# A change to a kernel

A Trainium2 kernel in raw Bass. Each change is traced through the code before it is run; then its result is given, and at the end why.

## The inputs

From the reference program:

~~~python
kernel_name = 'mk_gnn_preln_d1_gnn_r8_719f78'
~~~

The reference program's inputs, by name, type and shape:

~~~text
x: float32 [12500, 128]
src: int32 [212500]
dst: int32 [212500]
edge_attr_128: float32 [212500, 128]
edge_weight1: float32 [212500, 1]
L0_gnn_Wq: float32 [128, 128]
L0_gnn_bq: float32 [128]
L0_gnn_Wk: float32 [128, 128]
L0_gnn_bk: float32 [128]
L0_gnn_Wv: float32 [128, 128]
L0_gnn_bv: float32 [128]
L0_gnn_Wo: float32 [128, 128]
L0_gnn_bo: float32 [128]
L0_gnn_lam: float32 []
~~~

## The kernel

This version passes the check below. Parts that the changes do not touch are left out, as marked.

~~~python
import itertools
from contextlib import ExitStack
import concourse.bass as bass
from concourse import mybir
ALU = mybir.AluOpType
ACT = mybir.ActivationFunctionType
AX_X = mybir.AxisListType.X
F32 = mybir.dt.float32
I32 = mybir.dt.int32
BF16 = mybir.dt.bfloat16
P = 128
N, E, F = 12500, 212500, 128
H, D = 8, 16
SCALE = 1.0 / D ** 0.5
EPS = 1e-5
SLOPE = 0.1
NT = -(-N // P)
NPAD = P * NT
HALF = NT // 14
NSTEP = NT // HALF
NCH = -(-E // (P * P))
T = NCH * P
EPAD = P * T
SUP = 16
NSUP = P // SUP
GRP = 4
NG = SUP // GRP
QUAD = 4
RING = 2 * NG
RST = 4
A = 3
CH = A * H
W1 = P + 1
ROW = 3 * CH
BIG = 2.0 ** 100
NN = NT + 1
NCOL = NCH * NSUP
NQUAD = NCOL // QUAD
NGRP = NCOL * NG
LB = 11
NB = NN // LB
TINY = 2.0 ** -63
assert NCOL >= NN and NB * LB == NN and NB % 2 and NCOL % QUAD == 0 and SUP * H == P
def need(eng, sem, n):
    if not isinstance(n, int) or n > 0:
        eng.wait_ge(sem, n)
def gnn_kernel(nc, x, idx, dst_rows, dst_prev, dst_first, tile_first, ea, dist, wqvT, bqv, wkT, bk, woT, bo, lam,
               ident_in, iota_in, ramp_in, node_in, heads_in, out):
    q_tab = nc.dram_tensor("q_tab", (NPAD + P, F), F32, kind="Internal").ap()
    near_tab = nc.dram_tensor("near_tab", (NSUP, NCH, SUP, P), BF16, kind="Internal").ap()
    v_tab = nc.dram_tensor("v_tab", (NPAD, F), F32, kind="Internal").ap()
    pa_tab = nc.dram_tensor("pa_tab", (P, NCH, (A + 1) * W1), F32, kind="Internal").ap()
    state = nc.dram_tensor("state", (EPAD, ROW), F32, kind="Internal").ap()
# ... lines 54 to 58 left out
    with ExitStack() as ctx:
        def sb(name, shape, dt=F32):
            return ctx.enter_context(nc.sbuf_tensor(name, shape, dt))
        def sem(name):
            return ctx.enter_context(nc.semaphore(name))
# ... lines 64 to 84 left out
        def count(dve, m):
            dve.wait_ge(rows_in[m % 2], 16 * LB * (m // 2 + 1))
            need(dve, rows_used, m)
            nc.vector.tensor_tensor(le[:, :, :], rows_i[:, m % 2, :].rearrange("p (l i) -> p l i", i=P),
                                    nid[:, m * LB:(m + 1) * LB].unsqueeze(2).to_broadcast([P, LB, P]), ALU.is_le
                                    ).then_inc(le_ready, 1)
            dve.wait_ge(le_ready, m + 1)
            nc.vector.tensor_reduce(cnt[:, m * LB:(m + 1) * LB], le[:, :, :], AX_X, ALU.add).then_inc(rows_used, 1)
# ... lines 93 to 95 left out
def node_pass(nc, env):
# ... lines 97 to 104 left out
    NLOAD = 9
    PARTS = (range(0, HALF // 2 + 1), range(HALF // 2 + 1, HALF))
    with ExitStack() as ctx:
        def sb(name, shape, dt=F32):
            return ctx.enter_context(nc.sbuf_tensor(name, shape, dt))
        def psum(name, shape):
            return ctx.enter_context(nc.psum_tensor(name, shape, F32))
        def sem(name):
            return ctx.enter_context(nc.semaphore(name))
        xs = sb("xs", [P, NT, F])
# ... lines 115 to 123 left out
        hT_ps = psum("hT_ps", [P, 2, 8, P])
# ... lines 125 to 131 left out
        ones = sb("ones", [P, NN], BF16)
# ... lines 133 to 155 left out
        def by_chunk(tile):
            return tile.rearrange("p (c i) -> p c i", i=P)
# ... lines 158 to 194 left out
        def _(sp):
            def load(k, b):
                need(sp, stat_step, k - 1)
                sp.dma_start(xs[:, bass.ds(k * HALF, HALF), :].rearrange("p t f -> p (t f)"),
                             x_v[:, bass.ds(k * HALF * F, HALF * F)]).then_inc(x_in[b], 16)
            def store(k, b):
                sp.wait_ge(qv_copied, 2 * k + 2)
                sp.dma_start(q_v[:, bass.ds(k * HALF * F, HALF * F)], qs[:, b, :, :]).then_inc(q_out[b], 16)
                sp.dma_start(v_v[:, bass.ds(k * HALF * F, HALF * F)], vs[:, b, :, :]).then_inc(q_out[b], 16)
            sp.dma_start(first_i[:, :], dst_first.rearrange("o (p c) -> (o p) c", c=NCH)).then_inc(first_in, 16)
            sp.dma_start(ramp[:, :], env["ramp_in"].to_broadcast([P, P])).then_inc(first_in, 16)
            load(0, 0)
            sp.dma_start(dst_i[:, 0, :], dst_rows.rearrange("(p c) i -> p (c i)", p=P)).then_inc(dst_in, 16)
            load(1, 1)
            load(2, 0)
            load(3, 1)
            sp.dma_start(dst_i[:, 1, :], dst_prev).then_inc(prev_in, 16)
            sp.dma_start(dist_sb[:, :], env["dist"]).then_inc(dist_in, 16)
            load(4, 0)
            for q in range(QUAD):
                sp.dma_start(idx_sb[:, q, :], idx[q]).then_inc(idx_in[q], 16)
            sp.dma_start(bases[:, :], env["tile_first"]).then_inc(bases_in, 16)
            with sp.Fori(0, NSTEP // 2 - 3) as w:
                for b in range(2):
                    load(2 * w + 5 + b, 1 - b)
                    store(2 * w + b, b)
            load(NSTEP - 1, 1)
            for k in range(NSTEP - 6, NSTEP):
                store(k, k % 2)
            sp.wait_ge(zeros_ready, 1)
            sp.dma_start(q_tab[NPAD:NPAD + P, :], zeros[:, :]).then_inc(zeros_out, 16)
            sp.wait_ge(near_ready, 1)
            for a in range(NSUP):
                sp.dma_start(near_tab.rearrange("a c m i -> a m c i")[a], near[a * SUP:(a + 1) * SUP, :, :]
                             ).then_inc(near_out, 16)
            sp.wait_ge(pa_ready, 3)
            for a in range(A - 1):
                sp.dma_start(pa_tab[:, :, a * W1:(a + 1) * W1], pa[:, :, 0, :]).then_inc(pa_out, 16)
            sp.dma_start(pa_tab[:, :, (A - 1) * W1:], pa[:, :, :, :].rearrange("p c k i -> p c (k i)")
                         ).then_inc(pa_out, 16)
            sp.wait_ge(near_out, 16 * NSUP)
            sp.wait_ge(pa_out, 16 * A)
            sp.wait_ge(zeros_out, 16)
            for b in range(2):
                sp.wait_ge(q_out[b], 32 * (NSTEP // 2))
            sp.wait_ge(consts, 16 * NLOAD)
            sp.wait_ge(bases_in, 16)
        @block.scalar
        def _(act):
            act.dma_start(ident[:, :], env["ident_in"]).then_inc(consts, 16)
            act.dma_start(wqv_sb[:, :], env["wqvT"]).then_inc(consts, 16)
            act.dma_start(bqv_sb[:, :], env["bqv"].to_broadcast([P, 2 * F])).then_inc(consts, 16)
            act.dma_start(lam_sb[:, :], env["lam"].to_broadcast([P, 1])).then_inc(consts, 16)
            act.dma_start(nid[:, :], env["iota_in"]).then_inc(consts, 16)
            act.dma_start(wk_sb[:, :], env["wkT"]).then_inc(consts, 16)
            act.dma_start(bk_col[:, :], env["bk"]).then_inc(consts, 16)
            act.dma_start(heads[:, :, :].rearrange("p g m -> p (g m)"), env["heads_in"]).then_inc(consts, 16)
            act.dma_start(node_col[:, :], env["node_in"]).then_inc(consts, 16)
            def spread(k, b):
                act.wait_ge(mv_ready, k + 1)
                nc.scalar.activation(sd[:, bass.ds(k * HALF, HALF)], mv[:, b, :, 1], ACT.Sqrt,
                                     bias=eps_sb[:, 0:1]).then_inc(sd_ready, 1)
            def norm_relu(k, b):
                act.wait_ge(nmr_ready, k + 1)
                for j in range(HALF):
                    n = bass.ds(k * HALF + j, 1)
                    h = nc.scalar.activation(hb[:, b, j, :], xs[:, n, :].rearrange("p o f -> p (o f)"), ACT.Relu,
                                             bias=nmr[:, n], scale=rstd[:, n])
                h.then_inc(h_ready, 1)
            def copy_turned(k, b):
                act.wait_ge(hT_ready, k + 1)
                need(act, qv_ready, 2 * k - 2)
                nc.scalar.copy(hT[:, b, :, :], hT_ps[:, b, 0:HALF, :]).then_inc(hT_copied, 1)
            act.wait_ge(made, 1)
            spread(0, 0)
            spread(1, 1)
            norm_relu(0, 0)
            spread(2, 0)
            norm_relu(1, 1)
            copy_turned(0, 0)
            spread(3, 1)
            norm_relu(2, 0)
            with act.Fori(1, NSTEP // 2 - 1) as w:
                copy_turned(2 * w - 1, 1)
                spread(2 * w + 2, 0)
                norm_relu(2 * w + 1, 1)
                copy_turned(2 * w, 0)
                spread(2 * w + 3, 1)
                norm_relu(2 * w + 2, 0)
            copy_turned(NSTEP - 3, 1)
            norm_relu(NSTEP - 1, 1)
            copy_turned(NSTEP - 2, 0)
            copy_turned(NSTEP - 1, 1)
            act.wait_ge(clipped_ready, 1)
            nc.scalar.activation(clipped[:, :], clipped[:, :], ACT.Ln).then_inc(ln_ready, 1)
            act.wait_ge(ln_ready, 1)
            nc.scalar.activation(power[:, :], clipped[:, :], ACT.Exp, scale=lam_sb[:, 0:1]).then_inc(power_ready, 1)
        @block.tensor
        def _(pe):
            def turn(k, b):
                pe.wait_ge(h_ready, k + 1)
                need(pe, hT_copied, k - 1)
                for j in range(HALF):
                    t = nc.tensor.transpose(hT_ps[:, b, j, :], hb[:, b, j, :], ident[:, :])
                t.then_inc(hT_ready, 1)
            def project(k, b):
                pe.wait_ge(hT_copied, k + 1)
                for part, tiles in enumerate(PARTS):
                    need(pe, qv_copied, 2 * k - 1 + part)
                    for j in tiles:
                        m = nc.tensor.matmul(qv_ps[:, j, :], hT[:, b, j, :], wqv_sb[:, :], start=True, stop=True)
                    m.then_inc(qv_ready, 1)
            pe.wait_ge(marks_ready, 4)
            for c in range(NCH):
                nc.tensor.matmul(tiles_ps, at_row[:, c, :], under_col[:, c, :], start=c == 0, stop=False)
            for c in range(NCH):
                m = nc.tensor.matmul(tiles_ps, over_row[:, c, :], ones[:, :], start=False, stop=c == NCH - 1)
            m.then_inc(tiles_counted, 1)
            pe.wait_ge(consts, 16 * NLOAD)
            turn(0, 0)
            pe.wait_ge(tiles_ready, 2)
            turn(1, 1)
            project(0, 0)
            with pe.Fori(1, NSTEP // 2) as w:
                turn(2 * w, 0)
                project(2 * w - 1, 1)
                turn(2 * w + 1, 1)
                project(2 * w, 0)
            project(NSTEP - 1, 1)
        @block.gpsimd
        def _(pool):
            def batch(m):
                pool.wait_ge(tiles_ready, 2)
                need(pool, rows_used, m - 1)
                pool.sem_inc(pool_turns, 1)
                for j in range(LB):
                    pool.indirect_dma_start(out=rows_i[:, m % 2, j * P:(j + 1) * P], out_offset=None, in_=dst_rows,
                                            in_offset=bass.IndirectOffsetOnAxis(
                                                ap=tile_i[:, m * LB + j:m * LB + j + 1], axis=0)
                                            ).then_inc(rows_in[m % 2], 16)
            nc.gpsimd.memset(pa[:, :, 0, 0:1], -BIG).then_inc(pa_ready, 1)
            nc.gpsimd.memset(pa[:, :, 1, 0:1], 0.0).then_inc(pa_ready, 1)
            for m in range(NB):
                batch(m)
        @block.vector
        def _(dve):
            nc.vector.memset(eps_sb[:, :], EPS).then_inc(made, 1)
            nc.vector.memset(zeros[:, :], 0.0).then_inc(zeros_ready, 1)
            nc.vector.memset(ones[:, :], 1.0).then_inc(marks_ready, 1)
            def mark_tiles():
                part, row, col = (first_f[:, k, :] for k in range(3))
                def against(n, tile):
                    return ramp[:, 0:n].unsqueeze(1).to_broadcast([P, NCH, n]), tile.unsqueeze(2).to_broadcast([P, NCH, n])
                dve.wait_ge(first_in, 32)
                nc.vector.tensor_copy(part, first_i[:, :]).then_inc(first_step, 1)
                dve.wait_ge(first_step, 1)
                nc.vector.tensor_scalar(row, part, 1.0 / NT, 0.5 / NT - 0.5, ALU.mult, ALU.add).then_inc(first_step, 1)
                dve.wait_ge(first_step, 2)
                nc.vector.tensor_copy(first_i[:, :], row).then_inc(first_step, 1)
# ... lines 354 to 362 left out
            def take_tiles():
                dve.wait_ge(tiles_counted, 1)
                nc.vector.tensor_scalar(tile_f[:, :], tiles_ps, -1.0, 0.0, ALU.add, ALU.max).then_inc(tiles_ready, 1)
                dve.wait_ge(tiles_ready, 1)
                nc.vector.tensor_copy(tile_i[:, :], tile_f[:, :]).then_inc(tiles_ready, 1)
            def normalise(k, b):
                dve.wait_ge(sd_ready, k + 1)
                n = bass.ds(k * HALF, HALF)
                nc.vector.reciprocal(rstd[:, n], sd[:, n]).then_inc(rstd_ready, 1)
                dve.wait_ge(rstd_ready, k + 1)
                nc.vector.scalar_tensor_tensor(out=nmr[:, n], in0=mv[:, b, :, 0], scalar=-1.0, in1=rstd[:, n],
                                               op0=ALU.mult, op1=ALU.mult).then_inc(nmr_ready, 1)
            def node_stats(k, w, b):
                dve.wait_ge(x_in[b], 16 * (w + 1))
                for j in range(HALF):
                    s = nc.vector.bn_stats(stats[:, b, j, :],
                                           xs[:, bass.ds(k * HALF + j, 1), :].rearrange("p o f -> p (o f)"))
                s.then_inc(stat_step, 1)
                dve.wait_ge(stat_step, k + 1)
                need(dve, nmr_ready, k - 1)
                dve.sem_inc(dve_turns, 1)
                for j in range(HALF):
                    a = nc.vector.bn_aggr(mv[:, b, j, :], stats[:, b, j, :])
                a.then_inc(mv_ready, 1)
            def take_qv(k, w, b):
                need(dve, q_out[b], 32 * w)
                for part, tiles in enumerate(PARTS):
                    dve.wait_ge(qv_ready, 2 * k + 1 + part)
                    j0, j1 = tiles[0], tiles[-1] + 1
                    for o, c0 in ((qs, 0), (vs, F)):
                        c = nc.vector.tensor_tensor(o[:, b, j0:j1, :], qv_ps[:, j0:j1, c0:c0 + F],
                                                    bqv_sb[:, None, c0:c0 + F].to_broadcast([P, j1 - j0, F]),
                                                    ALU.add)
                    c.then_inc(qv_copied, 1)
            def pair(w, ahead):
                for b in range(2):
                    k = 2 * w + b
                    if ahead > b:
                        node_stats(k + 3, w + 1 + b, 1 - b)
                    if ahead >= b:
                        normalise(k + 2, b)
                    take_qv(k, w, b)
            def marks():
# ... lines 406 to 409 left out
                dve.wait_ge(step, 3)
                nc.vector.tensor_scalar(pen, by_chunk(same[:, :]), -1.0, BIG, ALU.add, ALU.mult).then_inc(step, 1)
                nc.vector.tensor_tensor(mine[:, :], dst_i[:, 0, :], nfirst[:, 1:2].to_broadcast([P, T]), ALU.is_equal
                                        ).then_inc(step, 1)
# ... lines 414 to 417 left out
                nc.vector.tensor_scalar(nfirst[:, 2:3], nfirst[:, 0:1], float(T), -1.0, ALU.is_equal, ALU.add
                                        ).then_inc(step, 1)
                nc.vector.tensor_scalar(nfirst[:, 3:4], nfirst[:, 0:1], -1.0, None, ALU.add).then_inc(step, 1)
                dve.wait_ge(step, 9)
                nc.vector.scalar_tensor_tensor(out=whole_pen[:, :], in0=nfirst[:, 2:3], scalar=BIG, in1=cont_pen[:, :],
                                               op0=ALU.mult, op1=ALU.add).then_inc(step, 1)
                nc.vector.tensor_copy(at_i[:, 0:1], nfirst[:, 3:4]).then_inc(step, 1)
                dve.wait_ge(step, 11)
                nc.vector.tensor_scalar(at_i[:, 1:2], at_i[:, 0:1], P - 1, None, ALU.bitwise_and).then_inc(step, 1)
                dve.wait_ge(step, 12)
                nc.vector.tensor_copy(at_f[:, 0:1], at_i[:, 1:2]).then_inc(step, 1)
                dve.wait_ge(step, 13)
                nc.vector.tensor_tensor(at_f[:, 1:2], nfirst[:, 3:4], at_f[:, 0:1], ALU.subtract).then_inc(step, 1)
                nc.vector.scalar_tensor_tensor(out=at_f[:, 2:3], in0=at_f[:, 0:1], scalar=float(SUP),
                                               in1=nid[:, NCOL:NCOL + 1], op0=ALU.mult, op1=ALU.add).then_inc(step, 1)
                dve.wait_ge(step, 15)
                nc.vector.scalar_tensor_tensor(out=at_f[:, 0:1], in0=at_f[:, 1:2], scalar=float(P), in1=at_f[:, 2:3],
                                               op0=ALU.mult, op1=ALU.add).then_inc(step, 1)
                dve.wait_ge(step, 16)
                nc.vector.tensor_copy(fix_i[:, :], at_f[:, 0:1]).then_inc(step, 1)
                dve.wait_ge(dist_in, 16)
                nc.vector.tensor_scalar(clipped[:, :], dist_sb[:, :], TINY, None, ALU.max).then_inc(clipped_ready, 1)
                nc.vector.tensor_scalar(keep[:, :], dist_sb[:, :], TINY, lam0[:, 0:1], ALU.is_ge, ALU.max
                                        ).then_inc(step, 1)
# ... lines 442 to 451 left out
            dve.wait_ge(consts, 16 * NLOAD)
            nc.vector.tensor_scalar(lam0[:, :], lam_sb[:, :], 0.0, None, ALU.is_le).then_inc(step, 1)
            pair(0, 2)
            for w in range(1, NSTEP // 2):
# ... lines 456 to 460 left out
            dve.wait_ge(power_ready, 1)
            nc.vector.tensor_tensor(att, by_chunk(power[:, :]), by_chunk(keep[:, :]), ALU.mult).then_inc(pa_ready, 1)
            count(dve, NB - 3)
def edge_pass(nc, env):
# ... lines 465 to 471 left out
    with ExitStack() as ctx:
        def sb(name, shape, dt=F32):
            return ctx.enter_context(nc.sbuf_tensor(name, shape, dt))
        def psum(name, shape):
            return ctx.enter_context(nc.psum_tensor(name, shape, F32))
        def sem(name):
            return ctx.enter_context(nc.semaphore(name))
# ... lines 479 to 498 left out
        def part_of(at, k, n):
            return flat[:, at:at + k * n].rearrange("p (k n) -> p k n", k=k)
# ... lines 501 to 563 left out
        def over_units(eng, unit):
            for q in range(QUAD):
                unit(0, q)
            with eng.Fori(1, NQUAD - 1) as h:
                for q in range(QUAD):
                    unit(h, q)
            for q in range(QUAD):
                unit(NQUAD - 1, q)
        def exists(h, q, m):
            return not (isinstance(h, int) and not 0 <= NG * (QUAD * h + q) + m < NGRP)
        def slot(q, m):
            return (NG * q + m) % RING, (NG * q + m) // RING
        def scanned(h, q):
            return None if isinstance(h, int) and QUAD * h + q < 1 else QUAD * h + q - 1
        @block.sync
        def _(sp):
            def unit(h, q):
                u = QUAD * h + q
                if not isinstance(h, int) or h > 0:
                    sp.wait_ge(qs_turned, NG * (u - QUAD + 1))
                    sp.dma_start(idx_sb[:, q, :], idx[bass.ds(u, 1), :, :].rearrange("a p n -> (a p) n")
                                 ).then_inc(idx_in[q], 16)
                need(sp, onehot_ready, NG * (u - QUAD + 1))
                sp.dma_start(near_sb[:, q, :, :].rearrange("p m i -> p (m i)"),
                             near_tab[bass.ds(u % NSUP, 1), bass.ds(u // NSUP, 1), :, :].rearrange(
                                 "a c m i -> (a c) (m i)").to_broadcast([P, SUP * P])).then_inc(near_in[q], 16)
                need(sp, k_ready, NG * (u - QUAD + 1))
                sp.dma_start(ea_sb[:, q, :], ea[bass.ds(u, 1), :, :].rearrange("a p n -> (a p) n")
                             ).then_inc(ea_in[q], 16)
                for g in range(NG):
                    r, _ = slot(q, g)
                    _, base = nc.values_load_multi_w_load_instructions(
                        bases[0:1, bass.ds(u * SUP + g * GRP, GRP)], engines=(mybir.EngineType.SP,),
                        min_val=0, max_val=N, skip_runtime_bounds_check_because="dst is a node's number")
                    need(sp, qd_ready, NG * u + g - RING + 1)
                    for j in range(GRP):
                        sp.dma_start(window[:, r, j, :], q_tab[bass.ds(base[j], P), :]).then_inc(window_in[r], 16)
                need(sp, weighted_ready, u - QUAD + 1)
                sp.dma_start(pa_sb[:, q, :, :].rearrange("p k i -> p (k i)"),
                             pa_tab[bass.ds(u % NSUP * SUP, SUP), bass.ds(u // NSUP, 1), :].to_broadcast(
                                 [SUP, H, (A + 1) * W1])).then_inc(pa_in[q], 16)
            over_units(sp, unit)
            for b in range(2):
                sp.wait_ge(rows_out[b], 16 * (NCOL // 2))
            sp.dma_start(ends_rows[:, :, :].rearrange("p k c -> p (k c)"), state_u[NCOL - NSUP:NCOL, P - 1, :, :]
                         ).then_inc(ends_in, 16)
            sp.wait_ge(ends_in, 16)
        @block.gpsimd
        def _(pool):
            def unit(h, q):
                u = QUAD * h + q
                pool.wait_ge(idx_in[q], 16 * (h + 1))
                for g in range(NG):
                    r, _ = slot(q, g)
                    need(pool, qs_turned, NG * u + g - RING + 1)
                    pool.sem_inc(pool_turns, 1)
                    for j in range(GRP):
                        pool.indirect_dma_start(
                            out=qsrc[:, r, j, :], out_offset=None, in_=q_tab,
                            in_offset=bass.IndirectOffsetOnAxis(
                                ap=idx_sb[:, q, g * GRP + j:g * GRP + j + 1], axis=0)
                        ).then_inc(q_in[r], 16)
            over_units(pool, unit)
            for b in range(2):
                pool.wait_ge(rows_out[b], 16 * (NCOL // 2))
            pool.indirect_dma_start(out=fix[:, :, :].rearrange("p k c -> p (k c)"), out_offset=None, in_=state,
                                    in_offset=bass.IndirectOffsetOnAxis(ap=fix_i[:, 0:1], axis=0)
                                    ).then_inc(fix_in, 16)
            pool.wait_ge(fixed_ready, 1)
            pool.indirect_dma_start(out=state, out_offset=bass.IndirectOffsetOnAxis(ap=fix_i[:, 0:1], axis=0),
                                    in_=fixed[:, :, :].rearrange("p k c -> p (k c)"), in_offset=None
                                    ).then_inc(fix_out, 16)
            pool.wait_ge(fix_out, 16)
        @block.tensor
        def _(pe):
            def sums_of_heads(h, q, m):
                n = NG * (QUAD * h + q) + m
                g = m % NG
                pe.wait_ge(prods_ready, n + 1)
                if g == 0:
                    need(pe, logits_used, QUAD * h + q + m // NG)
                for j in range(GRP):
                    t = nc.tensor.matmul(lg_ps[2 * SUP * j:2 * SUP * (j + 1), :, 1:W1], heads[:, g, :],
                                         prod[:, m % 2, :, j * P:(j + 1) * P], start=g == 0, stop=g == NG - 1)
                t.then_inc(heads_summed, 1)
            def keys(h, q, m):
                n = NG * (QUAD * h + q) + m
                p, g = (q + m // NG) % QUAD, m % NG
                if g == 0:
                    pe.wait_ge(ea_in[p], 16 * (h + (q + m // NG) // QUAD + 1))
                need(pe, kd_ready, n - 1)
                nc.tensor.matmul(k_ps[:, m % 2, :], wk_sb[:, :], ea_sb[:, p, g * GRP * P:(g + 1) * GRP * P],
                                 start=True, stop=True).then_inc(k_ready, 1)
            def pick(h, q, m):
                n = NG * (QUAD * h + q) + m
                r, w = slot(q, m)
                pe.wait_ge(window_in[r], 16 * GRP * (2 * h + w + 1))
                need(pe, qd_copied, n)
                pe.wait_ge(onehot_ready, n + 1)
                for j in range(GRP):
                    at = slice(j * P, (j + 1) * P)
                    t = nc.tensor.matmul(qd_ps[:, at], window[:, r, j, :], onehot[:, m % 2, at], start=True, stop=True)
                t.then_inc(qd_ready, 1)
            def turn(h, q, m):
                n = NG * (QUAD * h + q) + m
                r, w = slot(q, m)
                need(pe, prods_ready, n - 1)
                pe.wait_ge(q_in[r], 16 * GRP * (2 * h + w + 1))
                for j in range(GRP):
                    t = nc.tensor.transpose(qs_ps[:, m % 2, j * P:(j + 1) * P], qsrc[:, r, j, :], ident[:, :])
                t.then_inc(qs_turned, 1)
            def turn_sums(v, b, k):
                if k == 0:
                    pe.wait_ge(max_copied, v + 1)
                else:
                    pe.wait_ge(sums_ready, v + 1)
                need(pe, rows_ready, 3 * v + k)
                for a in range(A):
                    t = nc.tensor.transpose(t_ps[:, a * P:(a + 1) * P], sums[:, b, k, a, 1:W1],
                                            ident[:, :])
                t.then_inc(sums_turned, 1)
            def unit(h, q):
                v = scanned(h, q)
                for g in range(NG):
                    if exists(h, q, g + 1):
                        turn(h, q, g + 1)
                    if g < 3 and v is not None and (not isinstance(v, int) or v > 0):
                        turn_sums(v - 1, q % 2, g)
                    if exists(h, q, g + 1):
                        pick(h, q, g + 1)
                        keys(h, q, g + 1)
                    if exists(h, q, g - 1):
                        sums_of_heads(h, q, g - 1)
# ... lines 697 to 717 left out
        def _(act):
            def take_k(h, q, m):
                n = NG * (QUAD * h + q) + m
                act.wait_ge(k_ready, n + 1)
                need(act, prods_ready, n - 1)
                nc.scalar.activation(kq[:, m % 2, 0, :], k_ps[:, m % 2, :], ACT.Identity, bias=bk_col[:, 0:1]
                                     ).then_inc(k_copied, 1)
            def take_qd(h, q, m):
                n = NG * (QUAD * h + q) + m
                act.wait_ge(qd_ready, n + 1)
                nc.scalar.copy(kq[:, m % 2, 1, :], qd_ps[:, :]).then_inc(qd_copied, 1)
            def seed(v):
                act.wait_ge(heads_summed, NG * (v + 1))
                need(act, held_ready, v - 1)
                nc.scalar.copy(lg_ps[:, :, 0], held[:, bass.ds(v % NSUP, 1), 0, :].rearrange("p s a -> p (s a)"))
                need(act, sums_ready, v)
                nc.scalar.copy(terms[:, 0:2, :, 0], held[:, bass.ds(v % NSUP, 1), 1:3, :].rearrange(
                    "p s k a -> p (s k) a")).then_inc(terms_ready, 1)
            def take_max(v, b):
                act.wait_ge(max_ready, v + 1)
                nc.scalar.copy(sums[:, b, 0, :, :], max_ps[:, :, :]).then_inc(max_copied, 1)
            def exps(v):
                act.wait_ge(diffs_ready, v + 1)
                nc.scalar.activation(terms[:, 0, :, 1:W1], diffs[:, 1, :, 1:W1], ACT.Exp, scale=SCALE)
                nc.scalar.activation(max_ps[:, :, :], diffs[:, 0, :, :], ACT.Exp, scale=SCALE).then_inc(exps_ready, 1)
            def take_rows(v, b, k):
                act.wait_ge(sums_turned, 3 * v + k + 1)
                if k == 0:
                    need(act, rows_out[b], 16 * (v // 2))
                nc.scalar.copy(rows[:, b, :, k * CH:(k + 1) * CH].rearrange("p r (a h) -> p a r h", a=A),
                               t_ps[:, 0:A * P].rearrange("p (a r h) -> p a r h", a=A, h=H)
                               ).then_inc(rows_ready, 1)
            def hold(v, b):
                nc.scalar.copy(held[:, bass.ds(v % NSUP, 1), :, :].rearrange("p s k a -> p (s k) a"),
                               sums[:, b, :, :, P]).then_inc(held_ready, 1)
            def store(v, b):
                act.wait_ge(rows_ready, 3 * (v + 1))
                act.dma_start(state_u[bass.ds(v, 1), :, :, :].rearrange("u p r k -> (u p) (r k)"),
                              rows[:, b, :, :].rearrange("p r k -> p (r k)")).then_inc(rows_out[b], 16)
            def finish_unit(v, b):
                take_rows(v, b, 2)
                hold(v, b)
                store(v, b)
# ... lines 761 to 796 left out
        def _(dve):
# ... lines 798 to 800 left out
            def pick_mask(h, q, m):
                n = NG * (QUAD * h + q) + m
                p, g = (q + m // NG) % QUAD, m % NG
                if g == 0:
                    dve.wait_ge(near_in[p], 16 * (h + (q + m // NG) // QUAD + 1))
                need(dve, qd_ready, n - 1)
                nc.vector.tensor_scalar(onehot[:, m % 2, :].rearrange("p (j i) -> p j i", j=GRP),
                                        near_sb[:, p, :, :].rearrange("p (j g) i -> p g j i", g=NG)[:, g, :, :],
                                        node_col[:, 0:1], None, ALU.is_equal, ALU.add, accum_out=picked[:, m % 2:m % 2 + 1]
                                        ).then_inc(onehot_ready, 1)
            def products(h, q, g):
                n = NG * (QUAD * h + q) + g
                dve.wait_ge(k_copied, n + 1)
                dve.wait_ge(qd_copied, n + 1)
                need(dve, heads_summed, n - 1)
                nc.vector.scalar_tensor_tensor(out=prod[:, g % 2, 2, :], in0=k_ps[:, g % 2, :], scalar=bk_col[:, 0:1],
                                               in1=kq[:, g % 2, 1, :], op0=ALU.add, op1=ALU.mult
                                               ).then_inc(kd_ready, 1)
                dve.wait_ge(qs_turned, n + 1)
                nc.vector.tensor_tensor(prod[:, g % 2, 0:2, :],
                                        qs_ps[:, g % 2, :].unsqueeze(1).to_broadcast([P, 2, GRP * P]),
                                        kq[:, g % 2, :, :], ALU.mult).then_inc(prods_ready, 1)
            def running_max(v, p, n, b):
                dve.wait_ge(terms_ready, v + 1)
# ... lines 825 to 840 left out
            def running_sums(v, p, b):
                dve.wait_ge(exps_ready, v + 1)
                nc.vector.tensor_tensor(terms[:, 1, :, 1:W1], terms[:, 0, :, 1:W1],
                                        pa_sb[:, p, A, 1:W1].unsqueeze(1).to_broadcast([P, A, P]), ALU.mult
                                        ).then_inc(weighted_ready, 1)
                dve.wait_ge(weighted_ready, v + 1)
                for k in (1, 2):
                    s = nc.vector.tensor_tensor_scan(sums[:, b, k, :, :].rearrange("p a i -> p (a i)"),
                                                     max_ps[:, :, :].rearrange("p a i -> p (a i)"),
                                                     terms[:, k - 1, :, :].rearrange("p a i -> p (a i)"), 0.0,
                                                     ALU.mult, ALU.add)
                s.then_inc(sums_ready, 1)
            def unit(h, q):
                v = scanned(h, q)
                p, n = (q - 1) % QUAD, h + (q + QUAD - 1) // QUAD
                for g in range(NG):
                    products(h, q, g)
                    if exists(h, q, g + 2):
                        pick_mask(h, q, g + 2)
                    if g == 0 and v is not None:
                        running_max(v, p, n, 1 - q % 2)
                    if g == 3 and v is not None:
                        running_sums(v, p, 1 - q % 2)
# ... lines 864 to 895 left out
            def join_fix():
                dve.wait_ge(join_step, 6)
                dve.wait_ge(fix_in, 16)
                nc.vector.tensor_tensor(best[:, :], carry[:, 0, :], fix[:, 0, :], ALU.max).then_inc(join_step, 1)
                dve.wait_ge(join_step, 7)
                nc.vector.tensor_tensor(cdiff[:, 0, :], carry[:, 0, :], best[:, :], ALU.subtract)
# ... lines 902 to 904 left out
                for k in range(2):
                    nc.vector.tensor_tensor(part[:, k, 0, :], carry[:, 1 + k, :], cfac[:, 0, :], ALU.mult)
                    m = nc.vector.tensor_tensor(part[:, k, 1, :], fix[:, 1 + k, :], cfac[:, 1, :], ALU.mult)
                m.then_inc(join_step, 1)
                dve.wait_ge(join_step, 8)
# ... lines 910 to 912 left out
            def place(m0, m1):
# ... lines 914 to 916 left out
                dve.wait_ge(step, 1)
                nc.vector.tensor_scalar(at, last_f[:, m0 + 1:m1 + 1], -1.0, 0.0, ALU.add, ALU.max
                                        ).then_inc(edge_step, 1)
                dve.wait_ge(edge_step, 1)
                nc.vector.tensor_copy(e_i, at).then_inc(edge_step, 1)
                dve.wait_ge(edge_step, 2)
                nc.vector.tensor_scalar(low_i, e_i, P - 1, None, ALU.bitwise_and).then_inc(edge_step, 1)
                dve.wait_ge(edge_step, 3)
                nc.vector.tensor_copy(low, low_i).then_inc(edge_step, 1)
                dve.wait_ge(edge_step, 4)
                nc.vector.tensor_tensor(tile, at, low, ALU.subtract).then_inc(edge_step, 1)
                dve.wait_ge(edge_step, 5)
                nc.vector.tensor_scalar(row, tile, 1.0 / (P * NCH), 0.5 / NCH - 0.5, ALU.mult, ALU.add
                                        ).then_inc(edge_step, 1)
                dve.wait_ge(edge_step, 6)
# ... lines 932 to 934 left out
                dve.wait_ge(edge_step, 8)
                nc.vector.scalar_tensor_tensor(out=left, in0=row, scalar=-float(T), in1=tile, op0=ALU.mult, op1=ALU.add
                                               ).then_inc(edge_step, 1)
                dve.wait_ge(edge_step, 9)
                nc.vector.tensor_scalar(over, left, float(T), None, ALU.is_ge).then_inc(edge_step, 1)
                dve.wait_ge(edge_step, 10)
                nc.vector.tensor_tensor(row, row, over, ALU.add).then_inc(edge_step, 1)
                nc.vector.scalar_tensor_tensor(out=left, in0=over, scalar=-float(T), in1=left, op0=ALU.mult,
                                               op1=ALU.add).then_inc(edge_step, 1)
                dve.wait_ge(edge_step, 12)
                nc.vector.tensor_copy(row_i, row).then_inc(edge_step, 1)
                dve.wait_ge(edge_step, 13)
                nc.vector.tensor_scalar(four_i, row_i, SUP - 1, None, ALU.bitwise_and).then_inc(edge_step, 1)
                dve.wait_ge(edge_step, 14)
                nc.vector.tensor_copy(four, four_i).then_inc(edge_step, 1)
                dve.wait_ge(edge_step, 15)
                nc.vector.tensor_tensor(sofar, left, row, ALU.add).then_inc(edge_step, 1)
                dve.wait_ge(edge_step, 16)
                nc.vector.tensor_tensor(sofar, sofar, four, ALU.subtract).then_inc(edge_step, 1)
                dve.wait_ge(edge_step, 17)
                nc.vector.scalar_tensor_tensor(out=four, in0=low, scalar=float(SUP), in1=four, op0=ALU.mult,
                                               op1=ALU.add).then_inc(edge_step, 1)
                dve.wait_ge(edge_step, 18)
                nc.vector.scalar_tensor_tensor(out=at, in0=sofar, scalar=float(P), in1=four, op0=ALU.mult, op1=ALU.add
                                               ).then_inc(edge_step, 1)
                dve.wait_ge(edge_step, 19)
                nc.vector.tensor_copy(last_i[:, m0 + 1:m1 + 1], at).then_inc(edge_step, 1)
            for m in range(NB - 2, NB):
                count(dve, m)
            dve.wait_ge(env["rows_used"], NB)
            nc.vector.scalar_tensor_tensor(out=last_f[:, :], in0=tile_f[:, :], scalar=float(P), in1=cnt[:, :],
                                           op0=ALU.mult, op1=ALU.add).then_inc(step, 1)
            dve.wait_ge(step, 1)
            nc.vector.tensor_tensor(has[:, :], last_f[:, 1:NN], last_f[:, 0:NT], ALU.is_gt)
            place(0, NT)
            pick_mask(0, 0, 0)
            pick_mask(0, 0, 1)
            over_units(dve, unit)
            running_max(NCOL - 1, QUAD - 1, NQUAD, 1)
            running_sums(NCOL - 1, QUAD - 1, 1)
            nc.vector.tensor_copy(pens[:, 0, :], whole_pen[:, 0:1].to_broadcast([P, CH])).then_inc(pens_ready, 1)
            nc.vector.tensor_copy(pens[:, 1, :], cont_pen[:, 0:1].to_broadcast([P, CH])).then_inc(pens_ready, 1)
            nc.vector.memset(open_[:, 0, 0:1], -BIG)
            nc.vector.memset(open_[:, 1:3, 0:1], 0.0)
            dve.wait_ge(heads_summed, NGRP)
            join_ends()
            join_fix()
def out_pass(nc, env):
    ident, last_i, has, state, x_v, v_v, out_v = (env[k] for k in (
        "ident", "last_i", "has", "state", "x_v", "v_v", "out_v"))
    with ExitStack() as ctx:
        def sb(name, shape, dt=F32):
            return ctx.enter_context(nc.sbuf_tensor(name, shape, dt))
        def psum(name, shape):
            return ctx.enter_context(nc.psum_tensor(name, shape, F32))
        def sem(name):
            return ctx.enter_context(nc.semaphore(name))
        wo_sb = sb("wo_sb", [P, F])
        bo_sb = sb("bo_sb", [P, F])
        xs = sb("xs2", [P, RST, HALF, F])
        vs = sb("vs2", [P, RST, HALF, F])
        st = sb("st", [P, RST, HALF, 3, CH])
        rden = sb("rden", [P, HALF, CH])
        ratio = sb("ratio", [P, HALF, CH])
        score = sb("score", [P, HALF, H])
        score_m = sb("score_m", [P, HALF, H])
        hv = sb("hv", [P, 2, HALF, F])
        hvT = sb("hvT", [P, 2, HALF, P])
        z = sb("z", [P, HALF, F])
        y = sb("y", [P, HALF, F])
        res = sb("res", [P, 2, HALF, F])
        hT_ps = psum("hT_ps2", [P, 2, 8, P])
        z_ps = psum("z_ps", [P, 2, 8, P])
        wo_in = sem("wo_in")
        in_sem = [sem(f"in{r}") for r in range(RST)]
        pool_turns = sem("pool_turns2")
        st_in = [sem(f"st_in{r}") for r in range(RST)]
        step = [sem(f"node_step{i}") for i in range(4)]
        hv_ready = sem("hv_ready")
        hvT_ready = sem("hvT_ready")
        hvT_copied = sem("hvT_copied")
        z_ready = sem("z_ready")
        z_step = sem("z_step")
        y_step = sem("y_step")
        res_ready = sem("res_ready")
        res_out = [sem("res_out0"), sem("res_out1")]
        block = ctx.enter_context(nc.Block())
        @block.sync
        def _(sp):
            sp.dma_start(wo_sb[:, :], env["woT"]).then_inc(wo_in, 16)
            sp.dma_start(bo_sb[:, :], env["bo"].to_broadcast([P, F])).then_inc(wo_in, 16)
            for k in range(NSTEP):
                r = k % RST
                need(sp, res_ready, k - RST + 1)
                sp.dma_start(vs[:, r, :, :], v_v[:, k * HALF * F:(k + 1) * HALF * F]).then_inc(in_sem[r], 16)
                sp.dma_start(xs[:, r, :, :], x_v[:, k * HALF * F:(k + 1) * HALF * F]).then_inc(in_sem[r], 16)
        @block.gpsimd
        def _(pool):
            for k in range(NSTEP):
                need(pool, step[1], k - RST + 1)
                pool.sem_inc(pool_turns, 1)
                for j in range(HALF):
                    at = k * HALF + j + 1
                    pool.indirect_dma_start(out=st[:, k % RST, j, :, :].rearrange("p k c -> p (k c)"), out_offset=None,
                                            in_=state,
                                            in_offset=bass.IndirectOffsetOnAxis(ap=last_i[:, at:at + 1], axis=0)
                                            ).then_inc(st_in[k % RST], 16)
        @block.tensor
        def _(pe):
            def turn(k, b):
                pe.wait_ge(hv_ready, k + 1)
                for j in range(HALF):
                    t = nc.tensor.transpose(hT_ps[:, b, j, :], hv[:, b, j, :], ident[:, :])
                t.then_inc(hvT_ready, 1)
            def project(k, b):
                pe.wait_ge(hvT_copied, k + 1)
                need(pe, z_step, k - 1)
                for j in range(HALF):
                    m = nc.tensor.matmul(z_ps[:, b, j, :], hvT[:, b, j, :], wo_sb[:, :], start=True, stop=True)
                m.then_inc(z_ready, 1)
            pe.wait_ge(wo_in, 32)
            turn(0, 0)
            project(0, 0)
            turn(1, 1)
            project(1, 1)
            with pe.Fori(1, NSTEP // 2) as w:
                for b in range(2):
                    turn(2 * w + b, b)
                    project(2 * w + b, b)
        @block.scalar
        def _(act):
            def copy(k, b):
                act.wait_ge(hvT_ready, k + 1)
                nc.scalar.copy(hvT[:, b, :, :], hT_ps[:, b, 0:HALF, :]).then_inc(hvT_copied, 1)
            def store(k, b):
                act.wait_ge(res_ready, k + 1)
                act.dma_start(out_v[:, bass.ds(k * HALF * F, HALF * F)], res[:, b, :, :]).then_inc(res_out[b], 16)
            copy(0, 0)
            copy(1, 1)
            store(0, 0)
            with act.Fori(1, NSTEP // 2) as w:
                copy(2 * w, 0)
                store(2 * w - 1, 1)
                copy(2 * w + 1, 1)
                store(2 * w, 0)
            store(NSTEP - 1, 1)
            for b in range(2):
                act.wait_ge(res_out[b], 16 * (NSTEP // 2))
        @block.vector
        def _(dve):
            def scores(k, w, b):
                r = k % RST
                dve.wait_ge(st_in[r], 16 * HALF * (k // RST + 1))
                nc.vector.reciprocal(rden[:, :, :], st[:, r, :, 1, :]).then_inc(step[0], 1)
                dve.wait_ge(step[0], k + 1)
                nc.vector.tensor_tensor(ratio[:, :, :], st[:, r, :, 2, :], rden[:, :, :], ALU.mult
                                        ).then_inc(step[1], 1)
                dve.wait_ge(step[1], k + 1)
                nc.vector.tensor_reduce(score[:, :, :], ratio[:, :, :].rearrange("p t (a h) -> p t h a", a=3), AX_X,
                                        ALU.add).then_inc(step[2], 1)
                dve.wait_ge(step[2], k + 1)
                nc.vector.tensor_tensor(score_m[:, :, :], score[:, :, :],
                                        has[:, bass.ds(k * HALF, HALF)].unsqueeze(2).to_broadcast([P, HALF, H]),
                                        ALU.mult).then_inc(step[3], 1)
                dve.wait_ge(step[3], k + 1)
                need(dve, hvT_ready, k - 1)
                dve.wait_ge(in_sem[r], 32 * (k // RST + 1))
                nc.vector.tensor_tensor(hv[:, b, :, :].rearrange("p t (h d) -> p (t h) d", h=H),
                                        vs[:, r, :, :].rearrange("p t (h d) -> p (t h) d", h=H),
                                        score_m[:, :, :].rearrange("p t h -> p (t h)").unsqueeze(2).to_broadcast(
                                            [P, HALF * H, D]),
                                        ALU.mult).then_inc(hv_ready, 1)
            def finish(k, w, b):
                dve.wait_ge(z_ready, k + 1)
                nc.vector.tensor_tensor(z[:, :, :], z_ps[:, b, 0:HALF, :],
                                        bo_sb[:, None, :].to_broadcast([P, HALF, F]), ALU.add).then_inc(z_step, 1)
                dve.wait_ge(z_step, k + 1)
                nc.vector.scalar_tensor_tensor(out=y[:, :, :], in0=z[:, :, :], scalar=SLOPE, in1=z[:, :, :],
                                               op0=ALU.mult, op1=ALU.max).then_inc(y_step, 1)
                dve.wait_ge(y_step, k + 1)
                need(dve, res_out[b], 16 * w)
                nc.vector.tensor_tensor(res[:, b, :, :], y[:, :, :], xs[:, k % RST, :, :], ALU.add).then_inc(res_ready, 1)
            dve.wait_ge(wo_in, 32)
            for k in range(NSTEP):
                scores(k, k // 2, k % 2)
                if k > 1:
                    finish(k - 2, (k - 2) // 2, k % 2)
            for k in range(NSTEP - 2, NSTEP):
                finish(k, k // 2, k % 2)
def kernel(**inputs):
    import ml_dtypes
    import numpy as np
    import concourse.bacc as bacc
    from concourse.bass_utils import run_bass_kernel_spmd
    def padded(a, rows, value):
        tail = np.full((rows - a.shape[0],) + a.shape[1:], value, a.dtype)
        return np.concatenate([a, tail])
    g = {k: np.asarray(v) for k, v in inputs.items()}
    src = padded(g["src"], EPAD, 0)
    dst = padded(g["dst"], EPAD, N)
    before = np.concatenate([np.full(1, -1, dst.dtype), dst[:-1]])
    at = np.arange(P)
    def by_unit(a):
        return a.reshape((NSUP, GRP, NG, NCH, P) + a.shape[1:])
    ea = by_unit(padded(g["edge_attr_128"], EPAD, 0)).transpose(3, 0, 5, 2, 1, 4)
    arrays = {
        "x": padded(g["x"], NPAD, 0),
        "idx": by_unit(src).transpose(3, 0, 4, 2, 1).reshape(NCOL, P, SUP),
        "dst_rows": dst.reshape(P * NCH, P),
        "dst_prev": before.reshape(P, T),
        "dst_first": dst[::P].reshape(1, T),
        "tile_first": by_unit(dst)[..., 0].transpose(3, 0, 2, 1).reshape(1, T),
        "ea": ea.reshape(NCH * NSUP, F, SUP * P),
        "dist": padded(g["edge_weight1"], EPAD, 1).reshape(P, T),
        "wqvT": np.concatenate([g["L0_gnn_Wq"].T, g["L0_gnn_Wv"].T], axis=1),
        "bqv": np.concatenate([g["L0_gnn_bq"], g["L0_gnn_bv"]]).reshape(1, 2 * F),
        "wkT": g["L0_gnn_Wk"].T,
        "bk": g["L0_gnn_bk"].reshape(F, 1),
        "woT": g["L0_gnn_Wo"].T,
        "bo": g["L0_gnn_bo"].reshape(1, F),
        "lam": g["L0_gnn_lam"].reshape(1, 1),
        "ident": np.eye(P, dtype=np.float32),
        "iota": np.concatenate([np.arange(P)[:, None] * NT + np.arange(-1, NCOL - 1)[None, :],
                                (at // SUP * P * SUP + at % SUP)[:, None]], axis=1).astype(np.float32),
        "ramp": at.astype(np.float32).reshape(1, P),
        "node": at.astype(np.float32).reshape(P, 1),
        "heads": (at[:, None, None] // D + H * np.arange(NG)[None, :, None] == np.arange(2 * SUP)).astype(
            np.float32).reshape(P, NG * 2 * SUP),
    }
    nc = bacc.Bacc("TRN2", target_bir_lowering=False, num_devices=1)
    feeds, args = {}, []
    for name, a in arrays.items():
        a = np.ascontiguousarray(a)
        feeds[f"in_{name}"] = a
        args.append(nc.dram_tensor(f"in_{name}", a.shape, mybir.dt.from_np(a.dtype), kind="ExternalInput").ap())
    args.append(nc.dram_tensor("out_0", (NPAD, F), F32, kind="ExternalOutput").ap())
# ... lines 1171 to 1174 left out
~~~

## The check

Each version is built for the chip and then run in the instruction-level simulator with its race detector on. The run must end, and the outputs must be finite and agree with the reference within bounds. A version can fail by a data race, a semaphore race, a deadlock, NaN or inf, wrong values, a read of memory that it has not written, or a refusal by the build. The simulator fills memory that was never written with NaN and refuses most reads of bytes that still belong to an earlier tile.

## Change 1, to the kernel above

~~~diff
--- before.py
+++ after.py
@@ -990,21 +990,21 @@
         def sem(name):
             return ctx.enter_context(nc.semaphore(name))
         wo_sb = sb("wo_sb", [P, F])
-        bo_sb = sb("bo_sb", [P, F])
+        bo_sb = sb("bo_sb", [1, GRP, F])
+        ones = sb("ones2", [1, P])
         xs = sb("xs2", [P, RST, HALF, F])
         vs = sb("vs2", [P, RST, HALF, F])
         st = sb("st", [P, RST, HALF, 3, CH])
         rden = sb("rden", [P, HALF, CH])
         ratio = sb("ratio", [P, HALF, CH])
         score = sb("score", [P, HALF, H])
-        score_m = sb("score_m", [P, HALF, H])
         hv = sb("hv", [P, 2, HALF, F])
         hvT = sb("hvT", [P, 2, HALF, P])
-        z = sb("z", [P, HALF, F])
-        y = sb("y", [P, HALF, F])
+        z = sb("z", [P, 2, HALF, F])
         res = sb("res", [P, 2, HALF, F])
         hT_ps = psum("hT_ps2", [P, 2, 8, P])
         z_ps = psum("z_ps", [P, 2, 8, P])
+        score_m = hT_ps[:, :, HALF, 0:HALF * H].rearrange("p b (t h) -> p b t h", h=H)
         wo_in = sem("wo_in")
         in_sem = [sem(f"in{r}") for r in range(RST)]
         pool_turns = sem("pool_turns2")
@@ -1014,7 +1014,8 @@
         hvT_ready = sem("hvT_ready")
         hvT_copied = sem("hvT_copied")
         z_ready = sem("z_ready")
-        z_step = sem("z_step")
+        z_copied = sem("z_copied")
+        ones_set = sem("ones_set")
         y_step = sem("y_step")
         res_ready = sem("res_ready")
         res_out = [sem("res_out0"), sem("res_out1")]
@@ -1022,7 +1023,8 @@
         @block.sync
         def _(sp):
             sp.dma_start(wo_sb[:, :], env["woT"]).then_inc(wo_in, 16)
-            sp.dma_start(bo_sb[:, :], env["bo"].to_broadcast([P, F])).then_inc(wo_in, 16)
+            for j in range(GRP):
+                sp.dma_start(bo_sb[:, j, :], env["bo"]).then_inc(wo_in, 16)
             for k in range(NSTEP):
                 r = k % RST
                 need(sp, res_ready, k - RST + 1)
@@ -1048,11 +1050,16 @@
                 t.then_inc(hvT_ready, 1)
             def project(k, b):
                 pe.wait_ge(hvT_copied, k + 1)
-                need(pe, z_step, k - 1)
+                need(pe, res_ready, k - 1)
+                for j in range(0, HALF, GRP):
+                    n = min(GRP, HALF - j)
+                    nc.tensor.matmul(z_ps[:, b, j:j + n, :], ones[:, :], bo_sb[:, 0:n, :], start=True, stop=False)
                 for j in range(HALF):
-                    m = nc.tensor.matmul(z_ps[:, b, j, :], hvT[:, b, j, :], wo_sb[:, :], start=True, stop=True)
+                    m = nc.tensor.matmul(z_ps[:, b, j, :], hvT[:, b, j, :], wo_sb[:, :], start=False,
+                                         stop=j in (GRP - 1, HALF - 1))
                 m.then_inc(z_ready, 1)
-            pe.wait_ge(wo_in, 32)
+            pe.wait_ge(wo_in, 16 * (1 + GRP))
+            pe.wait_ge(ones_set, 1)
             turn(0, 0)
             project(0, 0)
             turn(1, 1)
@@ -1069,14 +1076,22 @@
             def store(k, b):
                 act.wait_ge(res_ready, k + 1)
                 act.dma_start(out_v[:, bass.ds(k * HALF * F, HALF * F)], res[:, b, :, :]).then_inc(res_out[b], 16)
+            def take_z(k, b):
+                act.wait_ge(z_ready, k + 1)
+                need(act, res_ready, k - 1)
+                nc.scalar.copy(z[:, b, :, :], z_ps[:, b, 0:HALF, :]).then_inc(z_copied, 1)
             copy(0, 0)
             copy(1, 1)
-            store(0, 0)
+            take_z(0, 0)
             with act.Fori(1, NSTEP // 2) as w:
                 copy(2 * w, 0)
+                take_z(2 * w - 1, 1)
+                store(2 * w - 2, 0)
+                copy(2 * w + 1, 1)
+                take_z(2 * w, 0)
                 store(2 * w - 1, 1)
-                copy(2 * w + 1, 1)
-                store(2 * w, 0)
+            take_z(NSTEP - 1, 1)
+            store(NSTEP - 2, 0)
             store(NSTEP - 1, 1)
             for b in range(2):
                 act.wait_ge(res_out[b], 16 * (NSTEP // 2))
@@ -1093,28 +1108,25 @@
                 nc.vector.tensor_reduce(score[:, :, :], ratio[:, :, :].rearrange("p t (a h) -> p t h a", a=3), AX_X,
                                         ALU.add).then_inc(step[2], 1)
                 dve.wait_ge(step[2], k + 1)
-                nc.vector.tensor_tensor(score_m[:, :, :], score[:, :, :],
+                need(dve, hvT_ready, k - 1)
+                nc.vector.tensor_tensor(score_m[:, b, :, :], score[:, :, :],
                                         has[:, bass.ds(k * HALF, HALF)].unsqueeze(2).to_broadcast([P, HALF, H]),
                                         ALU.mult).then_inc(step[3], 1)
                 dve.wait_ge(step[3], k + 1)
-                need(dve, hvT_ready, k - 1)
                 dve.wait_ge(in_sem[r], 32 * (k // RST + 1))
                 nc.vector.tensor_tensor(hv[:, b, :, :].rearrange("p t (h d) -> p (t h) d", h=H),
                                         vs[:, r, :, :].rearrange("p t (h d) -> p (t h) d", h=H),
-                                        score_m[:, :, :].rearrange("p t h -> p (t h)").unsqueeze(2).to_broadcast(
+                                        score_m[:, b, :, :].rearrange("p t h -> p (t h)").unsqueeze(2).to_broadcast(
                                             [P, HALF * H, D]),
                                         ALU.mult).then_inc(hv_ready, 1)
             def finish(k, w, b):
-                dve.wait_ge(z_ready, k + 1)
-                nc.vector.tensor_tensor(z[:, :, :], z_ps[:, b, 0:HALF, :],
-                                        bo_sb[:, None, :].to_broadcast([P, HALF, F]), ALU.add).then_inc(z_step, 1)
-                dve.wait_ge(z_step, k + 1)
-                nc.vector.scalar_tensor_tensor(out=y[:, :, :], in0=z[:, :, :], scalar=SLOPE, in1=z[:, :, :],
-                                               op0=ALU.mult, op1=ALU.max).then_inc(y_step, 1)
+                dve.wait_ge(z_copied, k + 1)
+                nc.vector.scalar_tensor_tensor(out=z_ps[:, b, 0:HALF, :], in0=z_ps[:, b, 0:HALF, :], scalar=SLOPE,
+                                               in1=z[:, b, :, :], op0=ALU.mult, op1=ALU.max).then_inc(y_step, 1)
                 dve.wait_ge(y_step, k + 1)
                 need(dve, res_out[b], 16 * w)
-                nc.vector.tensor_tensor(res[:, b, :, :], y[:, :, :], xs[:, k % RST, :, :], ALU.add).then_inc(res_ready, 1)
-            dve.wait_ge(wo_in, 32)
+                nc.vector.tensor_tensor(res[:, b, :, :], z_ps[:, b, 0:HALF, :], xs[:, k % RST, :, :], ALU.add).then_inc(res_ready, 1)
+            nc.vector.memset(ones[:, :], 1.0).then_inc(ones_set, 1)
             for k in range(NSTEP):
                 scores(k, k // 2, k % 2)
                 if k > 1:
~~~

### Trace

1. Hunks in order.
 - Buffers: `bo_sb` becomes [1, 4, 128] and `ones` [1, 128] is new. `z` is doubled and `y` is dropped. `score_m` becomes a view of PSUM `hT_ps[:, :, HALF, 0:HALF * H]`.
 - Semaphores: `z_step` is replaced by `z_copied`, and `ones_set` is new.
 - SP: four loads of `bo`, each adding 16 to `wo_in`.
 - PE: `project` waits on `res_ready`, opens each bank with a bias matmul, then accumulates. Its start waits are 80 on `wo_in` and 1 on `ones_set`.
 - ACT: `take_z` copies `z_ps` into `z`, and the stores move later.
 - DVE, scores: the `hvT_ready` wait moves ahead of the `score_m` write, which now goes to PSUM.
 - DVE, finish: it runs in place on `z_ps`. The `wo_in` wait becomes a memset of `ones`.

2. Constants: NT = 98, HALF = 7, NSTEP = 14, GRP = 4. One b-half of `hT_ps` is 8 × 128 × 4 = 4096 bytes, two banks. With banks counted from the start of `hT_ps`, half 0 holds j 0..3 in bank 0 and j 4..7 in bank 1; half 1 holds banks 2 and 3. `z_ps` takes the other four banks, so all eight are used. `score_m[:, b]` is 56 words in slot j = 7, in the same bank as slots 4..6.

3. Is the bias group sound? For j = 0, n = 4, the output is 512 fp32 words, exactly one bank. For j = 4, n = 3, it is 384 words in the next bank. Both have K = 1: `ones` [1,128] against `bo_sb` [1,n,128]. `start=True` clears that bank's written-bits, then sets them on the written columns on all 128 partitions. The seven `start=False` matmuls add onto bits that are set. The Trainium skill's PSUM page says stop has no effect on silicon; the last matmul in each bank (j = 3 and 6) carries it anyway. The sum is hv·Wo + bo, as before.

4. Are the bias operands written before they are read? SP issues one `wo_sb` load and four `bo_sb` loads, 5 × 16 = 80, and PE waits `16 * (1 + GRP)` = 80, the full total. `ones` is set by DVE's memset, and `pe.wait_ge(ones_set, 1)` covers it. DVE no longer reads `bo_sb`, so its dropped wait took nothing else away.

5. Is `z_ps` reused too early? `project(k)` waits `res_ready` ≥ k-1, so the last DVE read of step k-2 has finished. That step had itself waited on `z_copied`, so ACT's read is finished too. For k = 0 and 1 there is no earlier user; k = 2 waits 1; k = 13 waits 12. Closed by `need(pe, res_ready, k - 1)`.

6. Is `z` overwritten early? `take_z(k)` writes half b, last read by `finish(k-2)`, and waits `res_ready` ≥ k-1. In `finish`, `z_ps` is the only PSUM tensor input of the `scalar_tensor_tensor`; `z` is SBUF. The output is fp32 over the same elements as in0. The add waits `y_step`, and has one PSUM input and one SBUF input. max(0.1·z, z) is unchanged.

7. Can the new order block? ACT runs copy0, copy1, take_z0, then copy2, take_z1, store0, copy3, take_z2, store1. DVE runs scores 0, 1, 2, finish0, scores3, finish1.
 - finish0 needs take_z0, which needs turn1 and project0; both follow from scores 0 and 1.
 - store0 needs finish0, and nothing finish0 needs comes after store0.
 - project2 needs `res_ready` 1, from finish0. copy3 needs turn3, after project2 and scores3, all reachable.
 - At w = 6: copy12, take_z11, store10, copy13, take_z12, store11, then take_z13, store12, store13. finish13 needs the store of step 11, already issued.
 There is no cycle.

8. Now the PSUM `score_m`. PE side first: `turn(k-2, b)` wrote the same bank, and `need(dve, hvT_ready, k - 1)` now precedes the write, so that is ordered. `turn(k, b)` waits `hv_ready` ≥ k+1, after hv has read `score_m`. The read-back also waits `step[3]`.

9. ACT side: `nc.scalar.copy(hvT[:, b, :, :], hT_ps[:, b, 0:HALF, :])` reads slots 0..6, and slots 4..6 lie in the bank that `score_m` writes. Is copy(k-2) ordered before DVE's write at k? DVE never waits on `hvT_copied`, and `hvT_ready` ≥ k-1 is exactly what copy(k-2) itself waits for.
 An indirect path remains to be tested: scores(k) follows finish(k-3) on DVE, which waits `z_copied` ≥ k-2, raised by take_z(k-3). ACT issues copy(k-2) just before take_z(k-3), and the skill's PSUM page calls ACT's queue strict FIFO.
 - k = 3: finish0 waits take_z0, which stands after copy1. Covered by the queue's order.
 - k = 8: finish5 waits take_z5, after copy6. Covered likewise.
 - k = 13: finish10 waits take_z10, after copy11. Covered likewise.
 - k = 2: `if k > 1` first runs finish(0) after scores(2). There is no finish(-1), so no `z_copied` wait precedes the write.

10. The k = 2 case in full. DVE's waits are `st_in[2]`, `step[0..2]` ≥ 3 from itself, and `hvT_ready` ≥ 1. The gathers feeding `st_in[2]` wait on nothing from ACT or PE, since `need(pool, step[1], -1)` is empty. After turn(0) raises `hvT_ready` to 1, both ACT's copy(0,0) and DVE's write of `score_m[:, 0]` may go. The words differ (slots 0..6 against slot 7) but bank 1 and all four quadrants are shared. The skill's PSUM page says an ACT read with a DVE write in one bank and quadrant collides even at disjoint columns. The following hv read of `score_m` is in the same position.

11. How likely is an actual overlap? hv(0) releases turn(0), while DVE must still do all of scores(1) and three small operations of scores(2), fed by seven gathers a step. copy(0) will usually be over by then. A check that looks only at time or bytes would stay quiet; one that asks for an order per bank finds none.

12. Space: `z` and `y` trade evenly; the rest grows by under 2 KiB per partition.

13. Weighing: arithmetic, waits and ring order hold everywhere else. The one opening is scores(2) against copy(0,0) in bank 1 of `hT_ps`, unordered on every schedule though rarely simultaneous. The forecast is a data race by PSUM bank, with a fair chance that it goes unnoticed.

Verdict before the run: it fails with a data race (chance of passing: 42 in 100).

### Result

The version failed with a data race.

~~~text
PsumBankConflict: PSUM bank conflict (core 0): DVE WRITE(hT_ps2) and the earlier Activation READ(hT_ps2) both use PSUM bank 1, partitions 0-31, and nothing orders them: the earlier instruction is Activation instruction #2012 and engine DVE is only synchronized with Activation instructions through #2011.
Prior Instruction I-7199 : ACT TensorCopy wait:S[hvT_ready]>=1 out=[dt.float32@hvT_set:[[1792, 128], [1, 896]]] in=[dt.float32@hT_ps2_set:[[2048, 128], [1, 896]]]  update:S[hvT_copied]++1
Current Instruction I-7289 : DVE TensorTensor wait:S[hvT_ready]>=1 out=[dt.float32@hT_ps2_set+896:[[2048, 128], [1, 56]]] in=[dt.float32@score_set:[[56, 128], [1, 56]], dt.float32@has_set+14:[[98, 128], [1, 7], [0, 8]]] op=AluOpType.mult  update:S[node_step3]++1
~~~

## Trying a fix

Step 10 found it: the read is `copy(0, 0)`, waiting `hvT_ready` ≥ 1; the write, at `hT_ps2_set+896` (7 × 128) with `has_set+14` (2 × HALF), is `scores(2)`'s `score_m`. The repair makes DVE wait for that copy's own `hvT_copied` increment.

~~~diff
--- before.py
+++ after.py
@@ -1109,5 +1109,5 @@
                                         ALU.add).then_inc(step[2], 1)
                 dve.wait_ge(step[2], k + 1)
-                need(dve, hvT_ready, k - 1)
+                need(dve, hvT_copied, k - 1)
                 nc.vector.tensor_tensor(score_m[:, b, :, :], score[:, :, :],
                                         has[:, bass.ds(k * HALF, HALF)].unsqueeze(2).to_broadcast([P, HALF, H]),
~~~

`hvT_copied` ≥ k-1 means `copy(k-2)` has finished, and that copy waited for `turn(k-2)`, so both the bank and `hv` stay protected. The new risk is a cycle: before `copy(k-2)` ACT needs at most `take_z(k-4)` and `store(k-5)`, whose DVE steps precede `scores(k)`. Only ACT raises the semaphore, in order, and no space is added. A second fault hidden behind the first is the remaining doubt. Chance of passing: 90 in 100.

The patched version passed the check.

The run confirms that the one new wait orders the pair and uncovers no other fault in the simulator; the patched version was not run on a chip. The patch cures the fault: it puts `copy(0, 0)` before the `score_m` write of `scores(2)`, an order that the shared bank requires and that, by step 9, the trips from k = 3 on already had. A `score_m` kept in SBUF would also mend it, but would take back that part of the change.

## Why change 1 failed

Before the change `score_m` lay in SBUF, so `need(dve, hvT_ready, k - 1)` had only to keep `hv` from being overwritten under `turn(k-2)`; it never had to cover ACT.

The rule comes from the Trainium skill's PSUM page: accesses by two engines to one bank and quadrant must not coincide, even at disjoint columns. On a chip an actual overlap would raise the collision error and spoil data.

The trace in hindsight. The forecast was right. Step 9 decided it, by separating k = 2 from the later trips, and step 10 carried it through. The result settles the doubt of step 11 about the checker: it demands an order and reported the pair. How often the two accesses would coincide on a chip stays open.

To carry over. When a buffer moves from SBUF into spare columns of a PSUM bank, list every engine that touches that bank in the same quadrants and check that each access is ordered, by its own wait or through an earlier one, against the other engines' reads as well as their writes. Test the first trips separately, before a later loop wait supplies the order.
